# A change to a kernel

A Trainium2 kernel in raw Bass. Each change is traced through the code before it is run; then its result is given, and at the end why.

## The inputs

From the reference program:

~~~python
kernel_name = 'mk_decoder_postln_d1_seqx_r4_3d5645'
~~~

The reference program's inputs, by name, type and shape:

~~~text
x: float32 [8, 512, 256]
ctx_768: float32 [8, 512, 192]
L0_attn_Wq: float32 [256, 512]
L0_attn_Wk: float32 [256, 512]
L0_attn_Wv: float32 [256, 512]
L0_attn_Wo: float32 [512, 256]
L0_attn_bo: float32 [256]
L0_xattn_Wq: float32 [256, 256]
L0_xattn_Wk: float32 [192, 256]
L0_xattn_Wv: float32 [192, 256]
L0_xattn_Wo: float32 [256, 256]
L0_xattn_bo: float32 [256]
L0_ffn_U1: float32 [256, 64]
L0_ffn_V1: float32 [64, 1024]
L0_ffn_b1: float32 [1024]
L0_ffn_U2: float32 [1024, 64]
L0_ffn_V2: float32 [64, 256]
L0_ffn_b2: float32 [256]
~~~

## The kernel

This version passes the check below. Parts that the changes do not touch are left out, as marked.

~~~python
from contextlib import ExitStack
import concourse.bass as bass
from concourse import mybir
F32 = mybir.dt.float32
BF16 = mybir.dt.bfloat16
ALU = mybir.AluOpType
ACT = mybir.ActivationFunctionType
AX = mybir.AxisListType
P = 128
EPS = 1e-5
GELU_CUBIC = 0.044715
GELU_SCALE = 0.7978845608028654
STAGE1_AT = {
    1: [("cT", 0), ("cT", 1)],
    2: [("kX", 0), ("kX", 1)],
    3: [("vX", 0), ("vX", 1)],
    4: [("xT", 0), ("xT", 1)],
    5: [("k", 0), ("q", 0)],
    6: [("k", 1), ("q", 1)],
    7: [("k", 2), ("qT", 0)],
    8: [("k", 3), ("q", 2)],
    9: [("ek", 0), ("qT", 1)],
# ... lines 23 to 30 left out
}
Q_SUM_AT = {("q", 1): 0, ("qT", 0): 1, ("qT", 1): 2, ("qT", 2): 3}
STAGE2_AT = {
    1: ("oT", 0), 2: ("oT", 1), 3: ("y", 0), 4: ("y", 1), 6: ("x2T", 0), 7: ("x2T", 1), 8: ("f1", 0),
    9: ("f2", 0), 10: ("f2", 1), 11: ("f2", 2), 12: ("f2", 3), 13: ("f3", 0),
    14: ("f2", 4), 15: ("f2", 5), 16: ("f2", 6), 17: ("f2", 7), 18: ("f3", 1), 19: ("f4", 0), 20: ("f4", 1),
}
SLOTS = 22
EXP_LAG = 6
class Batch:
    def __init__(self, off, loop=None):
        self.off, self.loop = off, loop
    def shifted(self, by):
        return Batch(self.off + by, self.loop)
    @property
    def parity(self):
        return self.off % 2
    @property
    def first(self):
        return self.loop is None and self.off == 0
    def index(self):
        return self.off if self.loop is None else self.loop * 2 + self.off
    def count(self, per_batch, more):
        if self.loop is None:
            return self.off * per_batch + more
        return self.loop * (2 * per_batch) + (self.off * per_batch + more)
class Ring:
    def __init__(self, order, banks, full, free):
        self.place = {name: (n % len(banks), n // len(banks)) for n, name in enumerate(order)}
        self.uses = [len(order[i::len(banks)]) for i in range(len(banks))]
        self.banks, self.full, self.free = banks, full, free
    def bank(self, name):
        return self.banks[self.place[name][0]]
    def sem_full(self, name):
        return self.full[self.place[name][0]]
    def sem_free(self, name):
        return self.free[self.place[name][0]]
    def fills(self, name, batch):
        i, k = self.place[name]
        return batch.count(self.uses[i], k + 1)
    def frees(self, name, batch):
        i, k = self.place[name]
        return batch.count(self.uses[i], k + 1)
    def reads(self, name, batch):
        i, k = self.place[name]
        return batch.count(self.uses[i], k + 2)
# ... lines 77 to 85 left out
def decoder_layer(nc, x, ctx_768, a_wq, a_wk, a_wv, a_wo, a_bo, c_wq, c_wk, c_wv, c_wo, c_bo,
                  u1, v1, b1, u2, v2, b2, out):
    B, N, D = x.shape
    M, CD = ctx_768.shape[1:]
    HID = a_wq.shape[1]
    DH = 64
    HEADS, HD = 16, D // 16
    R, F = v1.shape
    T = N // P
    C = D // P
    J = HID // P
    GR = HEADS // 4
    NF = F // P
    UNITS = GR * T
    PARTS = 3 * HD
    PROD = 6 * HD
# ... lines 102 to 105 left out
    q_parts = nc.dram_tensor("q_parts", [HEADS, PARTS, N], BF16, kind="Internal").ap()
    k_parts = nc.dram_tensor("k_parts", [HEADS, PARTS, M], BF16, kind="Internal").ap()
    es = ExitStack()
    with es:
        def sb(name, shape, dt=F32):
            return es.enter_context(nc.sbuf_tensor(name, shape, dt))
        def sem(name):
            return es.enter_context(nc.semaphore(name))
        def sems(name, n):
            return [sem(f"{name}{i}") for i in range(n)]
# ... lines 116 to 132 left out
        G = sb("G", [P, J, D])
# ... lines 134 to 136 left out
        x1 = sb("x1", [P, T, D])
        st1, mv1, sd1, rs1 = sb("st1", [P, T, 6]), sb("mv1", [P, T, 2]), sb("sd1", [P, T]), sb("rs1", [P, T])
        part = sb("part", [P, 2, 3, N], BF16)
        rest = sb("rest", [P, 2, N])
        x1b = sb("x1b", [P, 2, T, D])
        vX = sb("vX", [P, 2, T, HEADS, HD + 1])
        QS = sb("QS", [P, HEADS, N], BF16)
        KS = sb("KS", [P, HEADS, M], BF16)
        mx = sb("mx", [P, GR, 4, T])
        mpart = sb("mpart", [4 * T, 2, 3, P], BF16)
        mrest = sb("mrest", [4 * T, 2, P])
# ... lines 148 to 151 left out
        oT = sb("oT", [P, C, N])
        x2 = sb("x2", [P, T, D])
        x2T = sb("x2T", [P, C, N])
        st2, mv2, sd2, rs2 = sb("st2", [P, T, 6]), sb("mv2", [P, T, 2]), sb("sd2", [P, T]), sb("rs2", [P, T])
# ... lines 156 to 158 left out
        r2 = sb("r2", [2 * R, N])
        def banks(name, n):
            return [es.enter_context(nc.psum_tensor(f"{name}{i}", [P, 512], F32)) for i in range(n)]
        order1 = [name for s in sorted(STAGE1_AT) for name in STAGE1_AT[s]]
        order2 = [STAGE2_AT[s] for s in sorted(STAGE2_AT)]
        order_max = []
        for s in range(4 * GR + 1):
            order_max += [("s", s, i) for i in range(4)] if s < 4 * GR else []
            order_max += [("m", s // 4 - 1)] if s % 4 == 0 and s else []
        order_exp = [("e", u, i) for u in range(UNITS) for i in range(4)]
        ring1 = Ring(order1, banks("ps_one", 2), sems("one_full", 2), sems("one_read", 2))
        ring2 = Ring(order2, banks("ps_two", 1), sems("two_full", 1), sems("two_read", 1))
        ring_max = Ring(order_max, banks("ps_max", 2), sems("max_full", 2), sems("max_read", 2))
        ring_exp = Ring(order_exp, banks("ps_exp", 2), sems("exp_full", 2), sems("exp_read", 2))
# ... lines 173 to 175 left out
        sp_alone, pool_alone, dve_alone, pe_alone = (sem(n) for n in ("sp_alone", "pool_alone", "dve_alone", "pe_alone"))
        x_loaded, c_loaded, stored = sem("x_loaded"), sem("c_loaded"), sem("stored")
        parts_written = sems("parts_written", 2)
# ... lines 179 to 184 left out
        stat1, mean1, sd1_ready, rs1_ready, x1_ready, x1b_ready = (sem(n) for n in (
            "stat1", "mean1", "sd1_ready", "rs1_ready", "x1_ready", "x1b_ready"))
        hi_ready, mid_ready, lo_ready = sem("hi_ready"), sem("mid_ready"), sem("lo_ready")
        mhi_ready, mrest_ready, mmid_ready, mlo_ready = (sem(n) for n in (
            "mhi_ready", "mrest_ready", "mmid_ready", "mlo_ready"))
# ... lines 190 to 192 left out
        stat2, mean2, sd2_ready, rs2_ready, x2_ready = (sem(n) for n in (
            "stat2", "mean2", "sd2_ready", "rs2_ready", "x2_ready"))
        hu_ready, hv_ready, tanh_ready, h_ready = sem("hu_ready"), sem("hv_ready"), sem("tanh_ready"), sem("h_ready")
        N_WEIGHTS = 16
        def unit_group(u):
            return u // T, u % T
        block = es.enter_context(nc.Block())
        def run(engine, slot):
            for s in range(SLOTS):
                slot(s, None, Batch(0), None)
            for s in range(SLOTS):
                slot(s, Batch(0), Batch(1), None)
            with engine.Fori(0, (B - 2) // 2) as i:
                for off in (1, 2):
                    b = Batch(off, i)
                    for s in range(SLOTS):
                        slot(s, b, b.shifted(1), b.shifted(-1))
            for s in range(SLOTS):
                slot(s, Batch(B - 1), None, Batch(B - 2))
            for s in range(SLOTS):
                slot(s, None, None, Batch(B - 1))
        @block.sync
        def _(sp):
# ... lines 216 to 229 left out
                sp.dma_start(v2_s[half * R:(half + 1) * R, :], v2).then_inc(w_loaded, 16)
            sp.dma_start(b1_s[:], b1.rearrange("(p f) -> p f", p=P)).then_inc(w_loaded, 16)
            def stack_in(g, b):
                for c in range(2):
                    if g // 2 == c:
                        sp.wait_ge(parts_written[c], b.count(96, 96))
                        sp.sem_inc(sp_alone, 1)
                hs = slice(4 * g, 4 * g + 4)
                for dst, src, first in ((QS, q_parts, 0), (KS, k_parts, 1)):
                    for row, rows in ((0, 3), (3, 2), (5, 1)):
                        at = (3 - rows) * HD if first else 0
                        sp.dma_start(dst[row * HD:(row + rows) * HD, hs, :],
                                     src[hs, at:at + rows * HD, :].rearrange("h r n -> r h n")).then_inc(stack_loaded[g], 16)
            def parts_out(c, which, b):
                k = 2 * which + c
                sp.wait_ge(lo_ready, b.count(4, k + 1))
                sp.sem_inc(sp_alone, 1)
                if which == 0:
                    for g in range(GR):
                        if not b.first:
                            sp.wait_ge(stack_loaded[g], b.count(96, 0))
                            sp.sem_inc(sp_alone, 1)
                dst = (k_parts, q_parts)[which]
                for i in range(3):
                    at = (i if which else 2 - i) * HD
                    sp.dma_start(dst[8 * c:8 * c + 8, at:at + HD, :], part[:, c, i, :]).then_inc(parts_written[c], 16)
            def slot(s, bx, b1_, b2_):
                if b1_ is not None and s == 0:
                    if not b1_.first:
                        sp.wait_ge(ring1.sem_full(("cT", 1)), ring1.fills(("cT", 1), b1_.shifted(-1)))
                        sp.sem_inc(sp_alone, 1)
                    sp.dma_start(c_s[:], c_v[b1_.index()]).then_inc(c_loaded, 16)
                    if not b1_.first:
                        sp.wait_ge(ring1.sem_full(("xTk", 0)), ring1.fills(("xTk", 0), b1_.shifted(-1)))
                        sp.sem_inc(sp_alone, 1)
                    if not b1_.first:
                        sp.wait_ge(ring1.sem_full(("xTk", 1)), ring1.fills(("xTk", 1), b1_.shifted(-1)))
                        sp.sem_inc(sp_alone, 1)
                    if not b1_.first:
                        sp.wait_ge(resid_ready, b1_.count(1, 0))
                        sp.sem_inc(sp_alone, 1)
                    sp.dma_start(x_s[:], x_v[b1_.index()]).then_inc(x_loaded, 16)
                if b1_ is not None:
                    names = STAGE1_AT.get(s, [])
                    for name in names:
                        if name in (("kX", 0), ("kX", 1)):
                            parts_out(name[1], 0, b1_)
                        if name in (("qX", 0), ("qX", 1)):
                            parts_out(name[1], 1, b1_)
                if bx is not None and s % 4 == 0 and s >= 4 and s // 4 - 1 < GR:
                    g = s // 4 - 1
                    sp.wait_ge(mlo_ready, bx.count(GR, g + 1))
                    sp.sem_inc(sp_alone, 1)
                    for i in range(3):
                        sp.dma_start(QS[PROD + i:PROD + i + 1, 4 * g:4 * g + 4, :].rearrange("a h (t n) -> a (h t) n", n=P),
                                     mpart[:, g % 2, i, :]).then_inc(maxrow_loaded[g], 16)
                if b2_ is not None and s == 20:
                    sp.wait_ge(x2_ready, b2_.count(8, 8))
                    sp.sem_inc(sp_alone, 1)
                    sp.dma_start(out_v[b2_.index()], x2[:]).then_inc(stored, 16)
                if b1_ is not None and s == SLOTS - 1:
                    for g in range(GR):
                        if bx is not None:
                            sp.wait_ge(ring_exp.sem_full(("e", 4 * g + 3, 2)), ring_exp.fills(("e", 4 * g + 3, 2), bx))
                            sp.sem_inc(sp_alone, 1)
                            sp.wait_ge(ring_exp.sem_full(("e", 4 * g + 3, 3)), ring_exp.fills(("e", 4 * g + 3, 3), bx))
                            sp.sem_inc(sp_alone, 1)
                        stack_in(g, b1_)
            run(sp, slot)
            sp.wait_ge(stored, 16 * (B + 1))
        @block.tensor
        def _(pe):
# ... lines 302 to 304 left out
            def mm(dst, lhsT, rhs, start, stop, **kw):
                return nc.tensor.matmul(dst, lhsT, rhs, start=start, stop=stop, **kw)
            def transpose(dst, src):
                return nc.tensor.transpose(dst, src, ident[0:src.shape[0], 0:src.shape[0]])
            def tile(t):
                return slice(t * P, (t + 1) * P)
# ... lines 311 to 408 left out
            def scores_for_max(s, i, b):
                g, t = unit_group(s)
                name, head = ("s", s, i), 4 * g + i
                if i == 0 and t == 0:
                    pe.wait_ge(stack_loaded[g], b.count(96, 96))
                pe.wait_ge(ring_max.sem_free(name), ring_max.frees(name, b))
                mm(ring_max.bank(name)[:], QS[0:PROD, head, tile(t)], KS[0:PROD, head, :], True, True)\
                    .then_inc(ring_max.sem_full(name), 1)
            def turn_max(g, b):
                name = ("m", g)
                for read, count in ring_max.all_read([("s", 4 * g + 3, 2), ("s", 4 * g + 3, 3)], b, then=name):
                    pe.wait_ge(read, count)
                transpose(ring_max.bank(name)[0:4 * T, 0:P], mx[:, g, :, :].rearrange("p h t -> p (h t)"))\
                    .then_inc(ring_max.sem_full(name), 1)
            def scores_for_exp(u, i, b):
                g, mc = unit_group(u)
                name, head = ("e", u, i), 4 * g + i
                if i == 0 and mc == 0:
                    pe.wait_ge(maxrow_loaded[g], b.count(48, 48))
                pe.wait_ge(ring_exp.sem_free(name), ring_exp.frees(name, b))
                mm(ring_exp.bank(name)[:], KS[0:PROD + 3, head, tile(mc)], QS[0:PROD + 3, head, :], True, True)\
                    .then_inc(ring_exp.sem_full(name), 1)
            def probs_times_v(u, b):
                g, mc = unit_group(u)
                if mc == 0:
                    if g or not b.first:
                        pe.wait_ge(o_ready, b.count(GR, g))
                    if g == 0:
                        for read, count in ring1.all_read([("vX", 0), ("vX", 1)], b):
                            pe.wait_ge(read, count)
                for read, count in ring_exp.all_read([("e", u, i) for i in range(4)], b):
                    pe.wait_ge(read, count)
                for i in range(4):
                    last = mm(ps_av[32 * i:32 * i + HD + 1, :], vX[:, b.parity, mc, 4 * g + i, :],
                              probs[:, 4 * (u % 2) + i, :], mc == 0, mc == T - 1, tile_position=(0, 32 * i))
                last.then_inc(av_done, 1)
            def turn_o(g, b):
                pe.wait_ge(o_copied, b.count(GR, g + 1))
                for t in range(T):
                    last = transpose(ps_av[:, tile(t)], oTs[:, tile(t)])
                last.then_inc(o_turned, 1)
            def slot(s, bx, b1_, b2_):
                ones = STAGE1_AT.get(s, []) if b1_ is not None else []
                u = s - EXP_LAG
                for i in range(2):
                    if bx is not None and s < UNITS:
                        scores_for_max(s, i, bx)
                if bx is not None and s >= EXP_LAG + 5 and (s - EXP_LAG - 5) % 4 == 0:
                    turn_o((s - EXP_LAG - 5) // 4, bx)
                if b2_ is not None and s == 0:
                    probs_times_v(UNITS - 1, b2_)
                for name in ones[:1]:
                    stage1(name, b1_)
                for i in range(2, 4):
                    if bx is not None and s < UNITS:
                        scores_for_max(s, i, bx)
                if bx is not None and s % 4 == 0 and 4 <= s <= UNITS:
                    turn_max(s // 4 - 1, bx)
                for i in range(2):
                    if bx is not None and 0 <= u < UNITS:
                        scores_for_exp(u, i, bx)
                if b2_ is not None and s == 0:
                    turn_o(GR - 1, b2_)
                for name in ones[1:]:
                    stage1(name, b1_)
                for i in range(2, 4):
                    if bx is not None and 0 <= u < UNITS:
                        scores_for_exp(u, i, bx)
                if b2_ is not None and s in STAGE2_AT:
                    stage2(STAGE2_AT[s], b2_)
                if bx is not None and 1 <= u <= UNITS - 1:
                    probs_times_v(u - 1, bx)
            run(pe, slot)
        @block.scalar
        def _(act):
            def stage1(name, b):
                kind, k = name
                ps = ring1.bank(name)
# ... lines 487 to 521 left out
            def exp_q(t, b):
                act.wait_ge(ring1.sem_free(("q", t)), ring1.reads(("q", t), b))
                nc.scalar.activation(qw[:, t % 2, :], qw[:, t % 2, :], ACT.Exp).then_inc(qexp_ready, 1)
            def stage2(name, b):
                kind, k = name
                ps = ring2.bank(name)
                if kind in ("y", "f4") or name == ("f3", 1):
                    return
                act.wait_ge(ring2.sem_full(name), ring2.fills(name, b))
                free = ring2.sem_free(name)
                if kind in ("oT", "x2T"):
                    dst = oT if kind == "oT" else x2T
                    nc.scalar.activation(dst[:, k, :], ps[:], ACT.Copy).then_inc(free, 1)
                if kind == "f1":
                    nc.scalar.activation(pT[:], ps[0:R, :], ACT.Copy).then_inc(free, 1)
                if kind == "f2":
                    if k >= 2:
                        act.wait_ge(h_ready, b.count(NF, k - 1))
                    nc.scalar.activation(hu[:, k % 2, :], ps[:], ACT.Identity, bias=b1_s[:, k:k + 1]).then_inc(hu_ready, 1)
                    nc.scalar.activation(hv[:, k % 2, :], ps[:], ACT.Square, bias=b1_s[:, k:k + 1]).then_inc(free, 1)
                if kind == "f3":
                    nc.scalar.activation(r2[:], ps[:], ACT.Copy, scale=0.5).then_inc(free, 1)
            def stage2_late(name, b):
                kind, k = name
                if kind == "f2":
                    act.wait_ge(hv_ready, b.count(NF, k + 1))
                    nc.scalar.activation(hv[:, k % 2, :], hv[:, k % 2, :], ACT.Tanh, scale=GELU_SCALE * GELU_CUBIC)\
                        .then_inc(tanh_ready, 1)
            def exp_scores(u, i, b):
                name = ("e", u, i)
                if u >= 2 or not b.first:
                    act.wait_ge(av_done, b.count(UNITS, u - 1))
                act.wait_ge(ring_exp.sem_full(name), ring_exp.fills(name, b))
                nc.scalar.activation(probs[:, 4 * (u % 2) + i, :], ring_exp.bank(name)[:], ACT.Exp)\
                    .then_inc(ring_exp.sem_free(name), 1)
            def copy_o(g, b):
                act.wait_ge(av_done, b.count(UNITS, 4 * (g + 1)))
                nc.scalar.activation(oTs[:], ps_av[:], ACT.Copy).then_inc(o_copied, 1)
            act.wait_ge(w_loaded, 16 * N_WEIGHTS)
            act.wait_ge(init_ready, 1)
            def slot(s, bx, b1_, b2_):
                ones = STAGE1_AT.get(s, []) if b1_ is not None else []
                u = s - EXP_LAG
                if bx is not None and s >= EXP_LAG + 5 and (s - EXP_LAG - 5) % 4 == 0:
                    copy_o((s - EXP_LAG - 5) // 4, bx)
                if b2_ is not None and s == 0:
                    copy_o(GR - 1, b2_)
                for name in ones[:1]:
                    stage1(name, b1_)
                for i in range(2):
                    if bx is not None and 0 <= u < UNITS:
                        exp_scores(u, i, bx)
                for name in ones[1:]:
                    stage1(name, b1_)
                for i in range(2, 4):
                    if bx is not None and 0 <= u < UNITS:
                        exp_scores(u, i, bx)
                for kind, k in ones:
                    if kind == "q":
                        exp_q(k, b1_)
                if b2_ is not None and s in STAGE2_AT:
                    stage2(STAGE2_AT[s], b2_)
                    stage2_late(STAGE2_AT[s], b2_)
            run(act, slot)
        @block.vector
        def _(dve):
# ... lines 588 to 597 left out
            def layernorm_stats(z, st, mv, k, s_stat, s_mean, b, per, base):
                for i in range(2):
                    t = 2 * k + i
                    nc.vector.bn_stats(out=st[:, t, :], in_=z[:, t, :]).then_inc(s_stat, 1)
                for i in range(2):
                    t = 2 * k + i
                    dve.wait_ge(s_stat, b.count(per, base + t + 1))
                    dve.sem_inc(dve_alone, 1)
                    nc.vector.bn_aggr(out=mv[:, t, :], in_=st[:, t, :]).then_inc(s_mean, 1)
            def normalise(z, mv, rs, s_done):
                for t in range(T):
                    nc.vector.tensor_scalar(z[:, t, :], z[:, t, :], mv[:, t, 0:1], rs[:, t:t + 1], ALU.subtract, ALU.mult)\
                        .then_inc(s_done, 1)
            def stage1(name, b):
# ... lines 612 to 638 left out
                if kind == "o":
                    dve.wait_ge(ring1.sem_full(name), ring1.fills(name, b))
                    dve.wait_ge(resid_ready, b.count(1, 1))
                    z = x1[:, 2 * k:2 * k + 2, :]
                    nc.vector.tensor_tensor(z, ps[:].rearrange("p (t d) -> p t d", d=D), z, ALU.add)\
                        .then_inc(ring1.sem_free(name), 1)
                    dve.wait_ge(ring1.sem_free(name), ring1.reads(name, b))
                    layernorm_stats(x1, st1, mv1, k, stat1, mean1, b, T, 0)
                    if k == 1:
                        dve.wait_ge(rs1_ready, b.count(1, 1))
                        normalise(x1, mv1, rs1, x1_ready)
                if kind in ("kX", "qX"):
                    n = k + (2 if kind == "qX" else 0)
                    dve.wait_ge(hi_ready, b.count(4, n + 1))
                    if n >= 2 or not b.first:
                        dve.wait_ge(lo_ready, b.count(4, n - 1))
                    nc.vector.scalar_tensor_tensor(rest[:, k, :], ps[:], HD ** -0.5 if kind == "qX" else 1.0, part[:, k, 0, :],
                                                   ALU.mult, ALU.subtract).then_inc(ring1.sem_free(name), 1)
# ... lines 657 to 664 left out
            def stage2(name, b):
                kind, k = name
                ps = ring2.bank(name)
                if kind in ("y", "f4"):
                    dve.wait_ge(ring2.sem_full(name), ring2.fills(name, b))
                    z = x2[:, 2 * k:2 * k + 2, :]
                    if kind == "y":
                        dve.wait_ge(stored, b.count(16, 16))
                        other = x1b[:, b.parity, 2 * k:2 * k + 2, :]
                        dve.wait_ge(x1b_ready, b.count(1, 1))
                    else:
                        other = z
                        dve.wait_ge(resid2_ready, b.count(1, 1))
                    nc.vector.tensor_tensor(z, ps[:].rearrange("p (t d) -> p t d", d=D), other, ALU.add)\
                        .then_inc(ring2.sem_free(name), 1)
                    dve.wait_ge(ring2.sem_free(name), ring2.reads(name, b))
                    base = 0 if kind == "y" else T
                    layernorm_stats(x2, st2, mv2, k, stat2, mean2, b, 2 * T, base)
                    if k == 1:
                        dve.wait_ge(rs2_ready, b.count(2, 1 + base // T))
                        normalise(x2, mv2, rs2, x2_ready)
                if kind == "f2":
                    dve.wait_ge(ring2.sem_free(name), ring2.reads(name, b))
                    dve.wait_ge(hu_ready, b.count(NF, k + 1))
                    nc.vector.scalar_tensor_tensor(hv[:, k % 2, :], hv[:, k % 2, :], 1.0 / GELU_CUBIC, hu[:, k % 2, :],
                                                   ALU.add, ALU.mult).then_inc(hv_ready, 1)
                if name == ("f3", 1):
                    dve.wait_ge(ring2.sem_full(name), ring2.fills(name, b))
                    dve.wait_ge(ring2.sem_free(("f3", 0)), ring2.reads(("f3", 0), b))
                    nc.vector.scalar_tensor_tensor(r2[:], ps[:], 0.5, r2[:], ALU.mult, ALU.add).then_inc(ring2.sem_free(name), 1)
            def stage2_late(name, b):
                kind, k = name
                if kind == "f2":
                    dve.wait_ge(tanh_ready, b.count(NF, k + 1))
                    if k >= 4:
                        dve.wait_ge(ring2.sem_full(("f3", 0)), ring2.fills(("f3", 0), b))
                    nc.vector.scalar_tensor_tensor(h[:, k % 4, :], hv[:, k % 2, :], 1.0, hu[:, k % 2, :], ALU.add, ALU.mult)\
                        .then_inc(h_ready, 1)
            def max_scores(s, i, b):
                g, t = unit_group(s)
                name = ("s", s, i)
                dve.wait_ge(ring_max.sem_full(name), ring_max.fills(name, b))
                nc.vector.tensor_reduce(mx[:, g, i, t:t + 1], ring_max.bank(name)[:], axis=AX.X, op=ALU.max)\
                    .then_inc(ring_max.sem_free(name), 1)
            def split_max(g, b):
                name = ("m", g)
                ps = ring_max.bank(name)[0:4 * T, 0:P]
                dve.wait_ge(ring_max.sem_full(name), ring_max.fills(name, b))
                if g >= 2:
                    dve.wait_ge(maxrow_loaded[g - 2], b.count(48, 48))
                else:
                    if not b.first:
                        dve.wait_ge(maxrow_loaded[g + 2], b.count(48, 0))
                nc.vector.tensor_scalar(mpart[:, g % 2, 0, :], ps, -1.0, None, ALU.mult).then_inc(mhi_ready, 1)
                dve.wait_ge(mhi_ready, b.count(GR, g + 1))
                nc.vector.scalar_tensor_tensor(mrest[:, g % 2, :], ps, -1.0, mpart[:, g % 2, 0, :], ALU.mult, ALU.subtract)\
                    .then_inc(ring_max.sem_free(name), 1)
            def divide_o(g, b):
                dve.wait_ge(o_turned, b.count(GR, g + 1))
                ps = ps_av[:].rearrange("p (t i d) -> p t i d", t=T, i=4)
                nc.vector.reciprocal(orec[:].unsqueeze(3), ps[:, :, :, HD:HD + 1]).then_inc(orec_ready, 1)
                dve.wait_ge(orec_ready, b.count(GR, g + 1))
                if g == 0:
                    for c in range(C):
                        if not b.first:
                            dve.wait_ge(ring2.sem_full(("oT", c)), ring2.fills(("oT", c), b.shifted(-1)))
                nc.vector.tensor_tensor(oN[:, :, 64 * g:64 * (g + 1)].rearrange("p t (i d) -> p t i d", i=4),
                                        ps[:, :, :, 0:HD], orec[:].unsqueeze(3).broadcast_to([P, T, 4, HD]), ALU.mult)\
                    .then_inc(o_ready, 1)
            def slot(s, bx, b1_, b2_):
                ones = STAGE1_AT.get(s, []) if b1_ is not None else []
                for i in range(2):
                    if bx is not None and s < UNITS:
                        max_scores(s, i, bx)
                if bx is not None and s >= EXP_LAG + 5 and (s - EXP_LAG - 5) % 4 == 0:
                    divide_o((s - EXP_LAG - 5) // 4, bx)
                for name in ones[:1]:
                    stage1(name, b1_)
                for i in range(2, 4):
                    if bx is not None and s < UNITS:
                        max_scores(s, i, bx)
                if bx is not None and s % 4 == 0 and 4 <= s <= UNITS:
                    split_max(s // 4 - 1, bx)
                if b2_ is not None and s == 0:
                    divide_o(GR - 1, b2_)
                for name in ones[1:]:
                    stage1(name, b1_)
                if b2_ is not None and s in STAGE2_AT:
                    stage2(STAGE2_AT[s], b2_)
                    stage2_late(STAGE2_AT[s], b2_)
            run(dve, slot)
        @block.gpsimd
        def _(pool):
            nc.gpsimd.memset(ident[:], 0.0).then_inc(const_ready, 1)
            pool.wait_ge(const_ready, 1)
            nc.gpsimd.affine_select(out=ident[:], in_=ident[:], compare_op=ALU.not_equal, fill=1.0, base=0,
# ... lines 761 to 765 left out
            def add_row(dst, src, row, s_done):
                return nc.gpsimd.tensor_tensor(dst, src, row[:].unsqueeze(1).broadcast_to([P, T, D]), ALU.add).then_inc(s_done, 1)
# ... lines 768 to 774 left out
            def stage1(name, b):
                kind, k = name
                if name == ("xT", 0):
                    pool.wait_ge(x_loaded, b.count(16, 16))
                    pool.sem_inc(pool_alone, 1)
                    if not b.first:
                        pool.wait_ge(x1b_ready, b.count(1, 0))
                        pool.sem_inc(pool_alone, 1)
                    for c in range(C):
                        if not b.first:
                            pool.wait_ge(ring1.sem_full(("x1T", c)), ring1.fills(("x1T", c), b.shifted(-1)))
                            pool.sem_inc(pool_alone, 1)
                    add_row(x1[:], x_s[:], bo_a, resid_ready)
                if kind in ("kX", "qX"):
                    n = k + (2 if kind == "qX" else 0)
                    pool.wait_ge(ring1.sem_free(name), ring1.reads(name, b))
                    pool.sem_inc(pool_alone, 1)
                    nc.gpsimd.tensor_copy(part[:, k, 1, :], rest[:, k, :]).then_inc(mid_ready, 1)
                    pool.wait_ge(mid_ready, b.count(4, n + 1))
                    pool.sem_inc(pool_alone, 1)
                    nc.gpsimd.tensor_tensor(part[:, k, 2, :], rest[:, k, :], part[:, k, 1, :], ALU.subtract).then_inc(lo_ready, 1)
                if name == ("o", 1):
                    rsqrt(mv1, sd1, rs1, mean1, sd1_ready, rs1_ready, b, 1, 1)
                if name == ("x1T", 0):
                    pool.wait_ge(x1_ready, b.count(T, T))
                    pool.sem_inc(pool_alone, 1)
                    if b.off >= 2:
                        pool.wait_ge(ring2.sem_free(("y", 1)), ring2.reads(("y", 1), b.shifted(-2)))
                        pool.sem_inc(pool_alone, 1)
                    add_row(x1b[:, b.parity, :, :], x1[:], bo_c, x1b_ready)
            def scale_q(t, b):
                pool.wait_ge(qrec_ready, b.count(T, t + 1))
                pool.sem_inc(pool_alone, 1)
                w = qw[:, t % 2, :].rearrange("p (h d) -> p h d", d=DH)
                nc.gpsimd.tensor_tensor(w, w, qrec[:, t % 2, :].unsqueeze(2).broadcast_to([P, HID // DH, DH]), ALU.mult)\
                    .then_inc(qn_ready, 1)
            def split_max(g, b):
                pool.wait_ge(ring_max.sem_free(("m", g)), ring_max.reads(("m", g), b))
                pool.sem_inc(pool_alone, 1)
                nc.gpsimd.tensor_copy(mpart[:, g % 2, 1, :], mrest[:, g % 2, :]).then_inc(mmid_ready, 1)
                pool.wait_ge(mmid_ready, b.count(GR, g + 1))
                pool.sem_inc(pool_alone, 1)
                nc.gpsimd.tensor_tensor(mpart[:, g % 2, 2, :], mrest[:, g % 2, :], mpart[:, g % 2, 1, :], ALU.subtract)\
                    .then_inc(mlo_ready, 1)
            def stage2(name, b):
                if name == ("y", 1):
                    rsqrt(mv2, sd2, rs2, mean2, sd2_ready, rs2_ready, b, 2, 1)
                if name == ("f4", 1):
                    rsqrt(mv2, sd2, rs2, mean2, sd2_ready, rs2_ready, b, 2, 2)
                if name == ("x2T", 1):
                    for c in range(C):
                        pool.wait_ge(ring2.sem_full(("x2T", c)), ring2.fills(("x2T", c), b))
                        pool.sem_inc(pool_alone, 1)
                    pool.wait_ge(x2_ready, b.count(2 * T, T))
                    pool.sem_inc(pool_alone, 1)
                    add_row(x2[:], x2[:], b2_s, resid2_ready)
            def slot(s, bx, b1_, b2_):
                ones = STAGE1_AT.get(s, []) if b1_ is not None else []
                for name in ones[:1]:
                    stage1(name, b1_)
                    if name in Q_SUM_AT:
                        scale_q(Q_SUM_AT[name], b1_)
                if bx is not None and s % 4 == 0 and 4 <= s <= UNITS:
                    split_max(s // 4 - 1, bx)
                for name in ones[1:]:
                    stage1(name, b1_)
                    if name in Q_SUM_AT:
                        scale_q(Q_SUM_AT[name], b1_)
                if b2_ is not None and s in STAGE2_AT:
                    stage2(STAGE2_AT[s], b2_)
            run(pool, slot)
_INS = ["x", "ctx_768", "L0_attn_Wq", "L0_attn_Wk", "L0_attn_Wv", "L0_attn_Wo", "L0_attn_bo", "L0_xattn_Wq", "L0_xattn_Wk",
        "L0_xattn_Wv", "L0_xattn_Wo", "L0_xattn_bo", "L0_ffn_U1", "L0_ffn_V1", "L0_ffn_b1", "L0_ffn_U2", "L0_ffn_V2", "L0_ffn_b2"]
def kernel(**inputs):
# ... lines 849 to 853 left out
    for name in _INS:
        a = np.ascontiguousarray(inputs[name])
        arrays[f"in_{name}"] = a
        args.append(nc.dram_tensor(f"in_{name}", a.shape, mybir.dt.from_np(a.dtype), kind="ExternalInput").ap())
    out = nc.dram_tensor("out_0", inputs["x"].shape, F32, kind="ExternalOutput").ap()
# ... lines 859 to 862 left out
~~~

## The check

Each version is built for the chip and then run in the instruction-level simulator with its race detector on. The run must end, and the outputs must be finite and agree with the reference within bounds. A version can fail by a data race, a semaphore race, a deadlock, NaN or inf, wrong values, a read of memory that it has not written, or a refusal by the build. The simulator fills memory that was never written with NaN and refuses most reads of bytes that still belong to an earlier tile.

## Change 1, to the kernel above

~~~diff
--- before.py
+++ after.py
@@ -31,12 +31,15 @@
 }
 Q_SUM_AT = {("q", 1): 0, ("qT", 0): 1, ("qT", 1): 2, ("qT", 2): 3}
 STAGE2_AT = {
-    1: ("oT", 0), 2: ("oT", 1), 3: ("y", 0), 4: ("y", 1), 6: ("x2T", 0), 7: ("x2T", 1), 8: ("f1", 0),
-    9: ("f2", 0), 10: ("f2", 1), 11: ("f2", 2), 12: ("f2", 3), 13: ("f3", 0),
-    14: ("f2", 4), 15: ("f2", 5), 16: ("f2", 6), 17: ("f2", 7), 18: ("f3", 1), 19: ("f4", 0), 20: ("f4", 1),
+    1: [("oT", 0), ("oT", 1)], 2: [("y", 0)], 3: [("y", 1)], 5: [("x2T", 0)], 6: [("x2T", 1)], 7: [("f1", 0)],
+    8: [("f2", 0)], 9: [("f2", 1)], 10: [("f2", 2)], 11: [("f2", 3)], 12: [("f2", 4)],
+    13: [("f3", 0), ("f2", 5)], 14: [("f2", 6)], 15: [("f2", 7)], 17: [("f3", 1)], 18: [("f4", 0)], 19: [("f4", 1)],
 }
+NORM1_AT, NORM2_AT, NORM3_AT = 16, 4, 20
 SLOTS = 22
+MAX_LAG = 1
 EXP_LAG = 6
+TURN_LAG = EXP_LAG + 5
 class Batch:
     def __init__(self, off, loop=None):
         self.off, self.loop = off, loop
@@ -160,11 +163,12 @@
         def banks(name, n):
             return [es.enter_context(nc.psum_tensor(f"{name}{i}", [P, 512], F32)) for i in range(n)]
         order1 = [name for s in sorted(STAGE1_AT) for name in STAGE1_AT[s]]
-        order2 = [STAGE2_AT[s] for s in sorted(STAGE2_AT)]
+        order2 = [name for s in sorted(STAGE2_AT) for name in STAGE2_AT[s]]
         order_max = []
-        for s in range(4 * GR + 1):
-            order_max += [("s", s, i) for i in range(4)] if s < 4 * GR else []
-            order_max += [("m", s // 4 - 1)] if s % 4 == 0 and s else []
+        for u in range(4 * GR + 1):
+            for i in range(4):
+                order_max += [("s", u, i)] if u < 4 * GR else []
+                order_max += [("m", u // 4 - 1)] if u % 4 == 0 and u and i == 1 else []
         order_exp = [("e", u, i) for u in range(UNITS) for i in range(4)]
         ring1 = Ring(order1, banks("ps_one", 2), sems("one_full", 2), sems("one_read", 2))
         ring2 = Ring(order2, banks("ps_two", 1), sems("two_full", 1), sems("two_read", 1))
@@ -230,9 +234,12 @@
                 sp.dma_start(v2_s[half * R:(half + 1) * R, :], v2).then_inc(w_loaded, 16)
             sp.dma_start(b1_s[:], b1.rearrange("(p f) -> p f", p=P)).then_inc(w_loaded, 16)
             def stack_in(g, b):
-                for c in range(2):
-                    if g // 2 == c:
-                        sp.wait_ge(parts_written[c], b.count(96, 96))
+                sp.wait_ge(parts_written[g // 2], b.count(96, 96))
+                sp.sem_inc(sp_alone, 1)
+                if not b.first:
+                    for i in (2, 3):
+                        name = ("e", 4 * g + 3, i)
+                        sp.wait_ge(ring_exp.sem_full(name), ring_exp.fills(name, b.shifted(-1)))
                         sp.sem_inc(sp_alone, 1)
                 hs = slice(4 * g, 4 * g + 4)
                 for dst, src, first in ((QS, q_parts, 0), (KS, k_parts, 1)):
@@ -262,39 +269,30 @@
                     if not b1_.first:
                         sp.wait_ge(ring1.sem_full(("xTk", 0)), ring1.fills(("xTk", 0), b1_.shifted(-1)))
                         sp.sem_inc(sp_alone, 1)
-                    if not b1_.first:
                         sp.wait_ge(ring1.sem_full(("xTk", 1)), ring1.fills(("xTk", 1), b1_.shifted(-1)))
                         sp.sem_inc(sp_alone, 1)
-                    if not b1_.first:
                         sp.wait_ge(resid_ready, b1_.count(1, 0))
                         sp.sem_inc(sp_alone, 1)
                     sp.dma_start(x_s[:], x_v[b1_.index()]).then_inc(x_loaded, 16)
+                if bx is not None and 0 <= s < GR - 1:
+                    stack_in(s + 1, bx)
                 if b1_ is not None:
-                    names = STAGE1_AT.get(s, [])
-                    for name in names:
-                        if name in (("kX", 0), ("kX", 1)):
-                            parts_out(name[1], 0, b1_)
-                        if name in (("qX", 0), ("qX", 1)):
-                            parts_out(name[1], 1, b1_)
-                if bx is not None and s % 4 == 0 and s >= 4 and s // 4 - 1 < GR:
-                    g = s // 4 - 1
+                    for kind, c in STAGE1_AT.get(s, []):
+                        if kind in ("kX", "qX"):
+                            parts_out(c, 0 if kind == "kX" else 1, b1_)
+                g, rest_of = divmod(s - MAX_LAG - 4, 4)
+                if bx is not None and rest_of == 0 and 0 <= g < GR:
                     sp.wait_ge(mlo_ready, bx.count(GR, g + 1))
                     sp.sem_inc(sp_alone, 1)
                     for i in range(3):
                         sp.dma_start(QS[PROD + i:PROD + i + 1, 4 * g:4 * g + 4, :].rearrange("a h (t n) -> a (h t) n", n=P),
                                      mpart[:, g % 2, i, :]).then_inc(maxrow_loaded[g], 16)
-                if b2_ is not None and s == 20:
+                if b2_ is not None and s == NORM3_AT:
                     sp.wait_ge(x2_ready, b2_.count(8, 8))
                     sp.sem_inc(sp_alone, 1)
                     sp.dma_start(out_v[b2_.index()], x2[:]).then_inc(stored, 16)
                 if b1_ is not None and s == SLOTS - 1:
-                    for g in range(GR):
-                        if bx is not None:
-                            sp.wait_ge(ring_exp.sem_full(("e", 4 * g + 3, 2)), ring_exp.fills(("e", 4 * g + 3, 2), bx))
-                            sp.sem_inc(sp_alone, 1)
-                            sp.wait_ge(ring_exp.sem_full(("e", 4 * g + 3, 3)), ring_exp.fills(("e", 4 * g + 3, 3), bx))
-                            sp.sem_inc(sp_alone, 1)
-                        stack_in(g, b1_)
+                    stack_in(0, b1_)
             run(sp, slot)
             sp.wait_ge(stored, 16 * (B + 1))
         @block.tensor
@@ -449,35 +447,34 @@
                 last.then_inc(o_turned, 1)
             def slot(s, bx, b1_, b2_):
                 ones = STAGE1_AT.get(s, []) if b1_ is not None else []
-                u = s - EXP_LAG
-                for i in range(2):
-                    if bx is not None and s < UNITS:
-                        scores_for_max(s, i, bx)
-                if bx is not None and s >= EXP_LAG + 5 and (s - EXP_LAG - 5) % 4 == 0:
-                    turn_o((s - EXP_LAG - 5) // 4, bx)
+                twos = STAGE2_AT.get(s, []) if b2_ is not None else []
+                um, ue = s - MAX_LAG, s - EXP_LAG
                 if b2_ is not None and s == 0:
                     probs_times_v(UNITS - 1, b2_)
-                for name in ones[:1]:
-                    stage1(name, b1_)
-                for i in range(2, 4):
-                    if bx is not None and s < UNITS:
-                        scores_for_max(s, i, bx)
-                if bx is not None and s % 4 == 0 and 4 <= s <= UNITS:
-                    turn_max(s // 4 - 1, bx)
-                for i in range(2):
-                    if bx is not None and 0 <= u < UNITS:
-                        scores_for_exp(u, i, bx)
-                if b2_ is not None and s == 0:
-                    turn_o(GR - 1, b2_)
-                for name in ones[1:]:
-                    stage1(name, b1_)
-                for i in range(2, 4):
-                    if bx is not None and 0 <= u < UNITS:
-                        scores_for_exp(u, i, bx)
-                if b2_ is not None and s in STAGE2_AT:
-                    stage2(STAGE2_AT[s], b2_)
-                if bx is not None and 1 <= u <= UNITS - 1:
-                    probs_times_v(u - 1, bx)
+                for i in range(4):
+                    if bx is not None and 0 <= um < UNITS:
+                        scores_for_max(um, i, bx)
+                    if bx is not None and 0 <= ue < UNITS:
+                        scores_for_exp(ue, i, bx)
+                    if i == 0:
+                        for name in ones[:1]:
+                            stage1(name, b1_)
+                    if i == 1:
+                        if bx is not None and um % 4 == 0 and 4 <= um <= UNITS:
+                            turn_max(um // 4 - 1, bx)
+                        if bx is not None and s >= TURN_LAG and (s - TURN_LAG) % 4 == 0:
+                            turn_o((s - TURN_LAG) // 4, bx)
+                        if b2_ is not None and s == 0:
+                            turn_o(GR - 1, b2_)
+                        for name in ones[1:]:
+                            stage1(name, b1_)
+                    if i == 2:
+                        for name in twos[:1]:
+                            stage2(name, b2_)
+                for name in twos[1:]:
+                    stage2(name, b2_)
+                if bx is not None and 1 <= ue <= UNITS - 1:
+                    probs_times_v(ue - 1, bx)
             run(pe, slot)
         @block.scalar
         def _(act):
@@ -541,7 +538,7 @@
                     nc.scalar.activation(hv[:, k % 2, :], ps[:], ACT.Square, bias=b1_s[:, k:k + 1]).then_inc(free, 1)
                 if kind == "f3":
                     nc.scalar.activation(r2[:], ps[:], ACT.Copy, scale=0.5).then_inc(free, 1)
-            def stage2_late(name, b):
+            def tanh_h(name, b):
                 kind, k = name
                 if kind == "f2":
                     act.wait_ge(hv_ready, b.count(NF, k + 1))
@@ -561,27 +558,29 @@
             act.wait_ge(init_ready, 1)
             def slot(s, bx, b1_, b2_):
                 ones = STAGE1_AT.get(s, []) if b1_ is not None else []
-                u = s - EXP_LAG
-                if bx is not None and s >= EXP_LAG + 5 and (s - EXP_LAG - 5) % 4 == 0:
-                    copy_o((s - EXP_LAG - 5) // 4, bx)
+                twos = STAGE2_AT.get(s, []) if b2_ is not None else []
+                ue = s - EXP_LAG
+                if bx is not None and s >= TURN_LAG and (s - TURN_LAG) % 4 == 0:
+                    copy_o((s - TURN_LAG) // 4, bx)
                 if b2_ is not None and s == 0:
                     copy_o(GR - 1, b2_)
-                for name in ones[:1]:
-                    stage1(name, b1_)
-                for i in range(2):
-                    if bx is not None and 0 <= u < UNITS:
-                        exp_scores(u, i, bx)
-                for name in ones[1:]:
-                    stage1(name, b1_)
-                for i in range(2, 4):
-                    if bx is not None and 0 <= u < UNITS:
-                        exp_scores(u, i, bx)
+                for i in range(4):
+                    if bx is not None and 0 <= ue < UNITS:
+                        exp_scores(ue, i, bx)
+                    if i == 1:
+                        for name in ones[:1]:
+                            stage1(name, b1_)
+                        if b2_ is not None:
+                            for name in STAGE2_AT.get(s - 1, []):
+                                tanh_h(name, b2_)
+                    if i == 2:
+                        for name in ones[1:]:
+                            stage1(name, b1_)
                 for kind, k in ones:
                     if kind == "q":
                         exp_q(k, b1_)
-                if b2_ is not None and s in STAGE2_AT:
-                    stage2(STAGE2_AT[s], b2_)
-                    stage2_late(STAGE2_AT[s], b2_)
+                for name in twos:
+                    stage2(name, b2_)
             run(act, slot)
         @block.vector
         def _(dve):
@@ -644,9 +643,6 @@
                         .then_inc(ring1.sem_free(name), 1)
                     dve.wait_ge(ring1.sem_free(name), ring1.reads(name, b))
                     layernorm_stats(x1, st1, mv1, k, stat1, mean1, b, T, 0)
-                    if k == 1:
-                        dve.wait_ge(rs1_ready, b.count(1, 1))
-                        normalise(x1, mv1, rs1, x1_ready)
                 if kind in ("kX", "qX"):
                     n = k + (2 if kind == "qX" else 0)
                     dve.wait_ge(hi_ready, b.count(4, n + 1))
@@ -680,19 +676,18 @@
                     dve.wait_ge(ring2.sem_free(name), ring2.reads(name, b))
                     base = 0 if kind == "y" else T
                     layernorm_stats(x2, st2, mv2, k, stat2, mean2, b, 2 * T, base)
-                    if k == 1:
-                        dve.wait_ge(rs2_ready, b.count(2, 1 + base // T))
-                        normalise(x2, mv2, rs2, x2_ready)
+                if name == ("f3", 1):
+                    dve.wait_ge(ring2.sem_full(name), ring2.fills(name, b))
+                    dve.wait_ge(ring2.sem_free(("f3", 0)), ring2.reads(("f3", 0), b))
+                    nc.vector.scalar_tensor_tensor(r2[:], ps[:], 0.5, r2[:], ALU.mult, ALU.add).then_inc(ring2.sem_free(name), 1)
+            def gelu_argument(name, b):
+                kind, k = name
                 if kind == "f2":
                     dve.wait_ge(ring2.sem_free(name), ring2.reads(name, b))
                     dve.wait_ge(hu_ready, b.count(NF, k + 1))
                     nc.vector.scalar_tensor_tensor(hv[:, k % 2, :], hv[:, k % 2, :], 1.0 / GELU_CUBIC, hu[:, k % 2, :],
                                                    ALU.add, ALU.mult).then_inc(hv_ready, 1)
-                if name == ("f3", 1):
-                    dve.wait_ge(ring2.sem_full(name), ring2.fills(name, b))
-                    dve.wait_ge(ring2.sem_free(("f3", 0)), ring2.reads(("f3", 0), b))
-                    nc.vector.scalar_tensor_tensor(r2[:], ps[:], 0.5, r2[:], ALU.mult, ALU.add).then_inc(ring2.sem_free(name), 1)
-            def stage2_late(name, b):
+            def gelu_product(name, b):
                 kind, k = name
                 if kind == "f2":
                     dve.wait_ge(tanh_ready, b.count(NF, k + 1))
@@ -733,25 +728,37 @@
                     .then_inc(o_ready, 1)
             def slot(s, bx, b1_, b2_):
                 ones = STAGE1_AT.get(s, []) if b1_ is not None else []
-                for i in range(2):
-                    if bx is not None and s < UNITS:
-                        max_scores(s, i, bx)
-                if bx is not None and s >= EXP_LAG + 5 and (s - EXP_LAG - 5) % 4 == 0:
-                    divide_o((s - EXP_LAG - 5) // 4, bx)
-                for name in ones[:1]:
-                    stage1(name, b1_)
-                for i in range(2, 4):
-                    if bx is not None and s < UNITS:
-                        max_scores(s, i, bx)
-                if bx is not None and s % 4 == 0 and 4 <= s <= UNITS:
-                    split_max(s // 4 - 1, bx)
-                if b2_ is not None and s == 0:
-                    divide_o(GR - 1, b2_)
-                for name in ones[1:]:
-                    stage1(name, b1_)
-                if b2_ is not None and s in STAGE2_AT:
-                    stage2(STAGE2_AT[s], b2_)
-                    stage2_late(STAGE2_AT[s], b2_)
+                twos = STAGE2_AT.get(s, []) if b2_ is not None else []
+                twos_before = STAGE2_AT.get(s - 1, []) if b2_ is not None else []
+                um = s - MAX_LAG
+                for i in range(4):
+                    if bx is not None and 0 <= um < UNITS:
+                        max_scores(um, i, bx)
+                    if i == 0:
+                        for name in twos_before:
+                            gelu_argument(name, b2_)
+                        if b1_ is not None and s == NORM1_AT:
+                            dve.wait_ge(rs1_ready, b1_.count(1, 1))
+                            normalise(x1, mv1, rs1, x1_ready)
+                        if b2_ is not None and s in (NORM2_AT, NORM3_AT):
+                            dve.wait_ge(rs2_ready, b2_.count(2, 1 if s == NORM2_AT else 2))
+                            normalise(x2, mv2, rs2, x2_ready)
+                    if i == 1:
+                        for name in ones[:1]:
+                            stage1(name, b1_)
+                        if bx is not None and um % 4 == 0 and 4 <= um <= UNITS:
+                            split_max(um // 4 - 1, bx)
+                    if i == 2:
+                        if bx is not None and s >= TURN_LAG and (s - TURN_LAG) % 4 == 0:
+                            divide_o((s - TURN_LAG) // 4, bx)
+                        if b2_ is not None and s == 0:
+                            divide_o(GR - 1, b2_)
+                        for name in ones[1:]:
+                            stage1(name, b1_)
+                for name in twos:
+                    stage2(name, b2_)
+                for name in twos_before:
+                    gelu_product(name, b2_)
             run(dve, slot)
         @block.gpsimd
         def _(pool):
@@ -789,7 +796,7 @@
                     n = k + (2 if kind == "qX" else 0)
                     pool.wait_ge(ring1.sem_free(name), ring1.reads(name, b))
                     pool.sem_inc(pool_alone, 1)
-                    nc.gpsimd.tensor_copy(part[:, k, 1, :], rest[:, k, :]).then_inc(mid_ready, 1)
+                    nc.gpsimd.tensor_scalar(part[:, k, 1, :], rest[:, k, :], 1.0, None, ALU.mult).then_inc(mid_ready, 1)
                     pool.wait_ge(mid_ready, b.count(4, n + 1))
                     pool.sem_inc(pool_alone, 1)
                     nc.gpsimd.tensor_tensor(part[:, k, 2, :], rest[:, k, :], part[:, k, 1, :], ALU.subtract).then_inc(lo_ready, 1)
@@ -811,7 +818,7 @@
             def split_max(g, b):
                 pool.wait_ge(ring_max.sem_free(("m", g)), ring_max.reads(("m", g), b))
                 pool.sem_inc(pool_alone, 1)
-                nc.gpsimd.tensor_copy(mpart[:, g % 2, 1, :], mrest[:, g % 2, :]).then_inc(mmid_ready, 1)
+                nc.gpsimd.tensor_scalar(mpart[:, g % 2, 1, :], mrest[:, g % 2, :], 1.0, None, ALU.mult).then_inc(mmid_ready, 1)
                 pool.wait_ge(mmid_ready, b.count(GR, g + 1))
                 pool.sem_inc(pool_alone, 1)
                 nc.gpsimd.tensor_tensor(mpart[:, g % 2, 2, :], mrest[:, g % 2, :], mpart[:, g % 2, 1, :], ALU.subtract)\
@@ -830,18 +837,17 @@
                     add_row(x2[:], x2[:], b2_s, resid2_ready)
             def slot(s, bx, b1_, b2_):
                 ones = STAGE1_AT.get(s, []) if b1_ is not None else []
-                for name in ones[:1]:
+                um = s - MAX_LAG
+                for n, name in enumerate(ones):
                     stage1(name, b1_)
                     if name in Q_SUM_AT:
                         scale_q(Q_SUM_AT[name], b1_)
-                if bx is not None and s % 4 == 0 and 4 <= s <= UNITS:
-                    split_max(s // 4 - 1, bx)
-                for name in ones[1:]:
-                    stage1(name, b1_)
-                    if name in Q_SUM_AT:
-                        scale_q(Q_SUM_AT[name], b1_)
-                if b2_ is not None and s in STAGE2_AT:
-                    stage2(STAGE2_AT[s], b2_)
+                    if n == 0 and bx is not None and um % 4 == 0 and 4 <= um <= UNITS:
+                        split_max(um // 4 - 1, bx)
+                if not ones and bx is not None and um % 4 == 0 and 4 <= um <= UNITS:
+                    split_max(um // 4 - 1, bx)
+                for name in STAGE2_AT.get(s, []) if b2_ is not None else []:
+                    stage2(name, b2_)
             run(pool, slot)
 _INS = ["x", "ctx_768", "L0_attn_Wq", "L0_attn_Wk", "L0_attn_Wv", "L0_attn_Wo", "L0_attn_bo", "L0_xattn_Wq", "L0_xattn_Wk",
         "L0_xattn_Wv", "L0_xattn_Wo", "L0_xattn_bo", "L0_ffn_U1", "L0_ffn_V1", "L0_ffn_b1", "L0_ffn_U2", "L0_ffn_V2", "L0_ffn_b2"]
~~~

### Trace

1. Hunks in order.
 - `STAGE2_AT` becomes lists with an earlier schedule. `NORM1_AT`, `NORM2_AT`, `NORM3_AT`, `MAX_LAG` and `TURN_LAG` are new.
 - `order2` is flattened. `order_max` places `m` after the second score of the next unit.
 - `stack_in` takes over the exp waits for its own batch minus one. Groups 1 to 3 load in slots 0 to 2 of the `bx` sweep, and group 0 stays at slot 21.
 - The max-row DMAs move to s = 5, 9, 13, 17. The store stays at 20.
 - The slot bodies of PE, ACT, DVE and Pool are re-interleaved.
 - The DVE normalise calls leave the stages, and gelu is split over two slots.
 - Two Pool `tensor_copy` calls become `tensor_scalar` by 1.0.

2. Does the max ring still match its issue order? PE runs with `um = s - 1`: score 0, score 1, `turn_max`, score 2, score 3. The list gives (4,0)=16, (4,1)=17, m0=18, (4,2)=19, (4,3)=20. At um=16 no score is issued, yet the i == 1 branch runs `turn_max(3)`, and the list holds `("m", 3)` there as entry 67. The total is 68, so each bank has 34 uses and the parity repeats per batch. DVE drains in the same order: max 0, max 1, `split_max`, max 2, max 3. The orders agree.

3. Does `turn_max` read `mx` too early? For g=0, scores (3,2)=14 and (3,3)=15 lie in banks 0 and 1, and m0 is in bank 0 after (4,0). The wait comes from `all_read(..., then=name)`, whose body is left out. Its printed arguments name both last scores and the new occupant. For g=3, (15,2)=65 and (15,3)=66 lie in banks 1 and 0, with m3=67 in bank 1. Nothing printed contradicts the waits.

4. Can PE and DVE block each other inside a slot? PE score 2 needs DVE max 0, or m's predecessor. Score 3 needs max 1, or in turn slots the m read. In slot 5, (4,3) needs m0 released by `split_max`, which DVE issues before max 2. `split_max` needs only `turn_max`, already issued, and an older `maxrow_loaded`. `divide_o` after max 2 needs `turn_o`, which PE issues at i == 1, before score 2. No cycle appears.

5. Exp ring, slot 6 onward. PE exp(ue,0) and exp(ue,1) need reads from the prior slot. Exp 2 needs ACT's exp 0, and exp 3 needs exp 1. ACT does exp 0 and exp 1 before its first stage1 and `tanh_h`. `scores_for_exp(0,0)` at s=6 waits for `maxrow_loaded[0]` at 48. SP issues those at s=5 after `mlo_ready`, which Pool raises at um=4, also s=5. Group 3 gives SP s=17 against PE s=18. That distance is enough.

6. Output turns. `TURN_LAG` is 11. At s=11 `copy_o(0)` needs `av_done` 4, and unit 3 is issued at ue=4, s=10. Unit 4 at the end of s=11 waits for `o_ready`, from `divide_o(0)` in that slot. Group 3 closes at slot 0 of the next sweep: PE runs unit 15, ACT copies, PE turns, DVE divides. Then `oT` is at slot 1. Closed by the order of those calls.

7. Ring 2 has one bank, so two names in one slot are suspect. Slot 1: PE writes oT 0 at i == 2 and oT 1 after the loop. ACT's `for name in twos` reads oT 0 first, needing nothing PE has postponed. Slot 13: f3 0 then f2 5. f3 0 needs h 0 to 3, and the product of f2 3 (slot 11) is at DVE's slot 12 end. ACT reads f3 0, releases the bank, and then serves f2 5.

8. Gelu buffers. f2 k at slot s has its argument at DVE s+1, i == 0, its tanh at ACT s+1, i == 1, and its product at DVE's s+1 end. ACT's next use of `hu[:, k % 2]` waits `h_ready` for product k-2, done by the end of slot s-1. For k=5 at slot 13 that is `h_ready` 4, from slot 12. Product 4 at slot 13 overwrites `h[:, 0]`, and `dve.wait_ge(ring2.sem_full(("f3", 0)), ...)` holds it until PE has read that slot. The last, k=7, is at slot 15 with its product at 16, and f3 1 is at 17. No name falls outside `STAGE2_AT.get(s - 1, [])`.

9. Moved normalise. y 1 is at slot 3, Pool's `rsqrt` ends its slot 3, DVE waits for `rs2_ready` 1 at slot 4, and x2T 0 is at 5. f4 1 is at 19, `rs2_ready` reaches 2, the normalise is at 20, and the store at 20 waits for `x2_ready` 8. The next y waits on `stored`. Statistics still precede through mean2 and rs2. For x1, o 1 and x1T sit in left-out lines of `STAGE1_AT`: x1T must not precede slot 16, and that cannot be read here. No printed line breaks it.

10. Do late stacks see overwritten DRAM? In the sweep with bx=0, b1=1, `stack_in(1..3, bx)` run at slots 0, 1, 2. kX of batch 1 is at slot 2, but in the SP body `stack_in(s + 1, bx)` stands before `parts_out`. `parts_out(c, 0, b1)` also waits `stack_loaded[g]` at `b.count(96, 0)` = 96 for every g. That covers k_parts, and q_parts as well because SP meets it before qX. Each `parts_written[c]` gains 2×3×16 = 96 a batch, so the 96-wait is exact; no later increment is issued before the last such wait.

11. Do late stacks overwrite QS or KS in use? `stack_in(g, b)` waits fills of e(4g+3, 2) and (…, 3) for `b.shifted(-1)`, one per bank. The TensorE page of the Trainium skill says matmuls complete in program order, so earlier reads are done too. `Batch(1, i).shifted(-1)` has off 0 with a loop, so `first` is False and the count at i=0 is batch 0's. The last sweep but one has bx = `Batch(B - 1)` and loads groups 1 to 3. PE needs group 1 at s=5, loaded from slot 0. Group 0 is issued at slot 21 and used at s=1. `stack_loaded[g]` still totals six DMAs, 96, as the DMA page's full-count rule requires.

12. Pool `tensor_scalar` reads SBUF fp32 and writes SBUF bf16, no PSUM. Multiplying by 1.0 leaves the value, so the rounding equals the copy's. `mid_ready` and `mmid_ready` keep their waits. Pool's `split_max` runs once whether `ones` is empty or not.

13. Forecast: no fault follows from the printed lines. The riskiest new access is the late load of groups 1 to 3 from q_parts and k_parts beside the next batch's `parts_out`, closed by `sp.wait_ge(stack_loaded[g], b.count(96, 0))` behind the earlier `stack_in`. What remains is the unseen slots of o 1 and x1T around slot 16. A pass is expected.

Verdict before the run: it passes the check (chance of passing: 82 in 100).

### Result

The version passed the check.

## Why change 1 passed

A near version deadlocked:

~~~text
DeadlockException: Deadlock detected!
simulate(): machine quiescent with 11 timeline(s) still parked — deadlock:
  Core 0: PE waits for ACT, ACT waits for PE.
  The program has branches, so an instruction said to be still to come may never run.
  Core 0: PE is stuck at I-2021 (Matmult, kernel.py:304): two_read0 (Sem105) is 13 and must be >= 14. ACT I-4159 (Activation, kernel.py:529) adds 1 on each pass of its loop, and ACT is stuck in that loop at I-4486; 75 more instructions would add to it.
[cut]
~~~

From that version to this one:

~~~diff
--- before.py
+++ after.py
@@ -470,6 +470,8 @@
                             stage1(name, b1_)
                     if i == 2:
-                        for name in twos:
+                        for name in twos[:1]:
                             stage2(name, b2_)
+                for name in twos[1:]:
+                    stage2(name, b2_)
                 if bx is not None and 1 <= ue <= UNITS - 1:
                     probs_times_v(ue - 1, bx)
~~~

The easiest place to break is slot 13, where `13: [("f3", 0), ("f2", 5)]` puts two stage 2 products on a ring of one bank. PE may write `("f2", 5)` only after ACT has read `("f3", 0)`, and ACT's slot reaches `for name in twos` only after all four `exp_scores`. The fourth needs PE's `scores_for_exp(ue, 3, bx)`.

The passing version issues `twos[:1]` at `i == 2` and `for name in twos[1:]` after the loop, so the fourth score is already queued. ACT can finish its exps, read `f3` and free the bank.

The near version issued both at `i == 2`. PE then stood at `f2` 5 with the fourth score behind it, while ACT likely stood at the exp of that score. The count agrees: `("f2", 5)` is entry 13 of `order2`, so its wait asks for 14 in the first batch. The read of `f2` 4, entry 11, gives 13, and only the read of `f3` 0, entry 12, gives 14. The message shows 13 and asks for 14.

Slot 1 also has two names, but `ue` is -5 there, so ACT has no exps to wait on. The rule comes from the code: with engine queues in order, neither may wait ahead of what the other needs before it can give what is waited for.

On a chip. No chip run of this version is shown, and a pass in the simulator leaves that open.

The trace in hindsight. Step 7 decided it: it picked out the two names that share one bank, and noted that the second of slot 1 comes after the loop. For slot 13 it stopped at "ACT reads f3 0, releases the bank" and did not test the fourth exp, which ACT must finish first and whose score PE issues before `twos[1:]`. Step 5 covered exp pairs but did not join them to stage 2, so the line that keeps the order was found only in part.

Step 3 leaned on the left-out `all_read`, and step 9 on unseen `STAGE1_AT` slots for `o` 1 and `x1T`. The pass settles both for the simulator.

To carry over. When a slot of an interleaved schedule gets two products on a one-bank ring, write out both engines' orders for that slot. Check that the second product does not stand ahead of work the reader needs before it can free the first.
